# A change to a kernel

A Trainium2 kernel in Tile for eight cores. Each change is traced through the code before it is run; then its result is given, and at the end why.

## The reference

~~~python
import numpy as np
import jax
import jax.numpy as jnp
def _softmax(x, axis=-1):
    return jax.nn.softmax(x, axis=axis)
def _gelu(x):
    return jax.nn.gelu(x, approximate=True)
def _silu(x):
    return jax.nn.silu(x)
def _sigmoid(x):
    return jax.nn.sigmoid(x)
def _layernorm(x, axis=-1, eps=1e-05):
    m = jnp.mean(x, axis=axis, keepdims=True)
    v = jnp.var(x, axis=axis, keepdims=True)
    return (x - m) / jnp.sqrt(v + eps)
def _scatter_add(tgt, idx, src, axis=0):
    return tgt.at[idx].add(src)
def _segment_sum(src, seg, n):
    return jax.ops.segment_sum(src, seg, n)
kernel_name = 'mk_seq_postln_d1_jaxref_r8_237d5a'
def setup_float32(seed: int=0):
    np.random.seed(seed)
    _w = jnp.asarray
    def _L0_attn_setup():
        import jax, jax.numpy as jnp
        import numpy as np
        NEG_INF = -1e+30
        def rotary_pos_emb(x):
            B, T, H, D = x.shape
            exponents = (jnp.arange(0, D, 2)[:D // 2] // D).astype(jnp.float32)
            freqs = 1.0 / jnp.power(jnp.float32(1000.0), exponents)
            theta = jnp.arange(T, dtype=jnp.float32)[:, None] * freqs[None, :]
            cos = jnp.cos(theta)[None, :, None, :]
            sin = jnp.sin(theta)[None, :, None, :]
            xr = x.astype(jnp.float32).reshape(B, T, H, D // 2, 2)
            x0, x1 = (xr[..., 0], xr[..., 1])
            out = jnp.stack([x0 * cos - x1 * sin, x0 * sin + x1 * cos], axis=-1)
            return out.reshape(B, T, H, D).astype(x.dtype)
        def attention_fwd(x, wq, wk, wv, wo, n_heads=32):
            B, T, C = x.shape
            hd = C // n_heads
            xq = (x @ wq.T).reshape(B, T, n_heads, hd)
            xk = (x @ wk.T).reshape(B, T, n_heads, hd)
            xv = (x @ wv.T).reshape(B, T, n_heads, hd)
            xq = rotary_pos_emb(xq)
            xk = rotary_pos_emb(xk)
            scale = hd ** (-0.5)
            scores = jnp.einsum('bqhd,bkhd->bhqk', xq, xk) * scale
            causal = jnp.tril(jnp.ones((T, T), dtype=bool))
            scores = jnp.where(causal[None, None], scores, NEG_INF)
            probs = jax.nn.softmax(scores.astype(jnp.float32), axis=-1).astype(xq.dtype)
            out = jnp.einsum('bhqk,bkhd->bqhd', probs, xv).reshape(B, T, C)
            return out @ wo.T
        key = jax.random.key(0)
        ks = jax.random.split(key, 5)
        B, T, C = (2, 256, 512)
        s = 0.02
        return {'x': jax.random.normal(ks[0], (B, T, C), jnp.float32), 'wq': jax.random.normal(ks[1], (C, C), jnp.float32) * s, 'wk': jax.random.normal(ks[2], (C, C), jnp.float32) * s, 'wv': jax.random.normal(ks[3], (C, C), jnp.float32) * s, 'wo': jax.random.normal(ks[4], (C, C), jnp.float32) * s}
    _L0_attn_in = _L0_attn_setup()
    def _L0_ffn_setup():
        import jax, jax.numpy as jnp
        import numpy as np
        RMS_EPS = 1e-05
        key = jax.random.key(0)
        k1, k2, k3, k4 = jax.random.split(key, 4)
        B, S, H, I = (1, 256, 512, 1792)
        x = jax.random.normal(k1, (B, S, H), dtype=jnp.float32)
        ln_w = jnp.ones((H,), dtype=jnp.float32)
        gate_w = jax.random.normal(k2, (I, H), dtype=jnp.float32) * 0.02
        up_w = jax.random.normal(k3, (I, H), dtype=jnp.float32) * 0.02
        down_w = jax.random.normal(k4, (H, I), dtype=jnp.float32) * 0.02
        return {'x': x, 'ln_w': ln_w, 'gate_w': gate_w, 'up_w': up_w, 'down_w': down_w}
    _L0_ffn_in = _L0_ffn_setup()
    _d = {'L0_attn_x': _L0_attn_in['x'], 'L0_attn_wq': _L0_attn_in['wq'], 'L0_attn_wk': _L0_attn_in['wk'], 'L0_attn_wv': _L0_attn_in['wv'], 'L0_attn_wo': _L0_attn_in['wo'], 'L0_ffn_ln_w': _L0_ffn_in['ln_w'], 'L0_ffn_gate_w': _L0_ffn_in['gate_w'], 'L0_ffn_up_w': _L0_ffn_in['up_w'], 'L0_ffn_down_w': _L0_ffn_in['down_w']}
    _x0 = _d['L0_attn_x']
    _d['L0_attn_x'] = jax.random.normal(jax.random.fold_in(jax.random.key(0), 1), (2, 1024, 512), dtype=_x0.dtype)
    del _x0
    return _d
def reference_float32(L0_attn_x, L0_attn_wq, L0_attn_wk, L0_attn_wv, L0_attn_wo, L0_ffn_ln_w, L0_ffn_gate_w, L0_ffn_up_w, L0_ffn_down_w):
    def _L0_attn_ref(x, wq, wk, wv, wo):
        import jax, jax.numpy as jnp
        import numpy as np
        NEG_INF = -1e+30
        def rotary_pos_emb(x):
            B, T, H, D = x.shape
            exponents = (jnp.arange(0, D, 2)[:D // 2] // D).astype(jnp.float32)
            freqs = 1.0 / jnp.power(jnp.float32(1000.0), exponents)
            theta = jnp.arange(T, dtype=jnp.float32)[:, None] * freqs[None, :]
            cos = jnp.cos(theta)[None, :, None, :]
            sin = jnp.sin(theta)[None, :, None, :]
            xr = x.astype(jnp.float32).reshape(B, T, H, D // 2, 2)
            x0, x1 = (xr[..., 0], xr[..., 1])
            out = jnp.stack([x0 * cos - x1 * sin, x0 * sin + x1 * cos], axis=-1)
            return out.reshape(B, T, H, D).astype(x.dtype)
        def attention_fwd(x, wq, wk, wv, wo, n_heads=32):
            B, T, C = x.shape
            hd = C // n_heads
            xq = (x @ wq.T).reshape(B, T, n_heads, hd)
            xk = (x @ wk.T).reshape(B, T, n_heads, hd)
            xv = (x @ wv.T).reshape(B, T, n_heads, hd)
            xq = rotary_pos_emb(xq)
            xk = rotary_pos_emb(xk)
            scale = hd ** (-0.5)
            scores = jnp.einsum('bqhd,bkhd->bhqk', xq, xk) * scale
            causal = jnp.tril(jnp.ones((T, T), dtype=bool))
            scores = jnp.where(causal[None, None], scores, NEG_INF)
            probs = jax.nn.softmax(scores.astype(jnp.float32), axis=-1).astype(xq.dtype)
            out = jnp.einsum('bhqk,bkhd->bqhd', probs, xv).reshape(B, T, C)
            return out @ wo.T
        return attention_fwd(x, wq, wk, wv, wo)
    def _L0_ffn_ref(x, ln_w, gate_w, up_w, down_w):
        import jax, jax.numpy as jnp
        import numpy as np
        RMS_EPS = 1e-05
        var = jnp.mean(jnp.square(x), axis=-1, keepdims=True)
        nx = x * jax.lax.rsqrt(var + RMS_EPS) * ln_w
        g = jnp.einsum('bsh,ih->bsi', nx, gate_w)
        u = jnp.einsum('bsh,ih->bsi', nx, up_w)
        return jnp.einsum('bsi,hi->bsh', jax.nn.silu(g) * u, down_w)
    x = L0_attn_x
    x = _layernorm(x + _L0_attn_ref(x, L0_attn_wq, L0_attn_wk, L0_attn_wv, L0_attn_wo), axis=-1)
    x = _layernorm(x + _L0_ffn_ref(x, L0_ffn_ln_w, L0_ffn_gate_w, L0_ffn_up_w, L0_ffn_down_w), axis=-1)
    return x
_drawn_inputs = setup_float32
def setup_float32(seed=0):
    import zlib
    import numpy as np
    out = dict(_drawn_inputs(seed))
    spreads = {'L0_ffn_ln_w': (1.0, 0.2)}
    factors = {'L0_attn_wq': 8.0, 'L0_attn_wk': 8.0, 'L0_attn_wv': 3.126, 'L0_attn_wo': 3.157}
    for name, (base, spread) in spreads.items():
        noise = np.random.default_rng([zlib.crc32(name.encode()), seed]).standard_normal(out[name].shape)
        drawn = base * np.exp(spread * noise) if base else spread * noise
        out[name] = jnp.asarray(drawn.astype(out[name].dtype))
    for name, factor in factors.items():
        out[name] = (out[name] * factor).astype(out[name].dtype)
    return out
def setup_inputs():
    return {k: jnp.asarray(v).astype(jnp.bfloat16) for k, v in setup_float32(0).items()}
def reference(**inputs):
    out = reference_float32(**{k: v.astype(jnp.float32) for k, v in inputs.items()})
    return jax.tree.map(lambda v: v.astype(jnp.bfloat16), out)
~~~

## The kernel

This version passes the check below. Parts that the changes do not touch are left out, as marked.

~~~python
from contextlib import ExitStack
import numpy as np
import concourse.bass as bass
from concourse import mybir
BF = mybir.dt.bfloat16
F32 = mybir.dt.float32
I32 = mybir.dt.int32
AF = mybir.ActivationFunctionType
ALU = mybir.AluOpType
AX = mybir.AxisListType
GROUPS = [list(range(8))]
PSUM = bass.MemoryType.PSUM
EPS = 1e-5
NEG = -1e30
SHIFT = 64.0
FLOOR = 72.0
BOUND = 1.05
ROUNDS = ((0, 2), (1, 3))
NW = 256 + 3 * 896
VMASK = ()
KDMA = (1, 2, 3)
CHUNKS = (0, 2, 1, 3)
def input_shard_spec():
    hg = ("core_a", "core_b")
    return {
        "L0_attn_wq": (hg, None),
        "L0_attn_wk": (hg, None),
        "L0_attn_wv": (hg, None),
        "L0_attn_wo": (hg, "hbm"),
        "L0_ffn_ln_w": (hg,),
        "L0_ffn_gate_w": ("hbm", hg),
        "L0_ffn_up_w": ("hbm", hg),
        "L0_ffn_down_w": (hg, "hbm"),
    }
def _tables():
    t = np.arange(1024, dtype=np.float64)
    rows = np.stack([np.cos(t), np.sin(t), -np.sin(t)])
    return np.ascontiguousarray(rows.reshape(3, 8, 128).transpose(2, 0, 1).reshape(128, 24)).astype(np.float32)
class Step:
    def __init__(self, name, eng, dur, deps, fn, acq, rel, lat):
        self.name, self.eng, self.dur, self.deps, self.fn, self.acq, self.rel, self.lat = name, eng, dur, deps, fn, acq, rel, lat
class Plan:
    SYNC = 0.14
    def __init__(self, slots):
        self.slots = dict(slots)
        self.steps = {}
        self.uses = {}
        self.soft = []
        self.bonus = {}
    def add(self, name, eng, dur, deps=(), fn=None, acq=(), rel=(), lat=0.0):
        assert name not in self.steps, name
        eng = eng if isinstance(eng, dict) else {eng: dur}
        for d in deps:
            assert d in self.steps, (name, d)
        self.steps[name] = Step(name, eng, min(eng.values()), tuple(deps), fn, tuple(acq), tuple(rel), lat)
        for k in rel:
            self.uses[k] = self.uses.get(k, 0) + 1
# ... lines 58 to 67 left out
        before = {s.name: list(s.deps) for s in steps}
# ... lines 69 to 127 left out
def kernel(tc, ins, outs):
# ... lines 129 to 134 left out
    with ExitStack() as st:
        cst = st.enter_context(tc.tile_pool(name="cst", bufs=1))
        wk_pool = st.enter_context(tc.tile_pool(name="work", bufs=2))
        pp = st.enter_context(tc.tile_pool(name="probs", bufs=6))
        ps_sc = st.enter_context(tc.tile_pool(name="ps_sc", bufs=2, space=PSUM))
        ps_pv = st.enter_context(tc.tile_pool(name="ps_pv", bufs=1, space=PSUM))
        ps_mm = st.enter_context(tc.tile_pool(name="ps_mm", bufs=3, space=PSUM))
        warm = cst.tile([1, 2], F32, name="warm")
        nc.vector.memset(warm[:], 0.0)
        zer = cst.tile([128, 272], BF, name="zer")
# ... lines 145 to 148 left out
        xt_in = [cst.tile([128, 2, 512], BF, name=f"xin{c}") for c in range(4)]
        wqkv_n = cst.tile([128, 3, 512], BF, name="wqkv_n")
        for i, w in enumerate((wq, wk, wv)):
            nc.scalar.dma_start(out=wqkv_n[:, i, :], in_=w[:, :])
        tab = cst.tile([128, 3, 8], F32, name="tab")
# ... lines 154 to 160 left out
        lnw1 = cst.tile([128, 1], BF, name="lnw1")
        nc.sync.dma_start(out=lnw1[:], in_=lnw[:].rearrange("(p o) -> p o", o=1))
        wo_n = cst.tile([128, 256], BF, name="wo_n")
        nc.sync.dma_start(out=wo_n[:], in_=wo[:, :])
        gu_n = cst.tile([128, 2, 7, 128], BF, name="gu_n")
        nc.sync.dma_start(out=gu_n[:, 0], in_=gw[:, :].rearrange("(n p) c -> p n c", p=128))
        nc.sync.dma_start(out=gu_n[:, 1], in_=uw[:, :].rearrange("(n p) c -> p n c", p=128))
        d_n = cst.tile([128, 896], BF, name="d_n")
        nc.sync.dma_start(out=d_n[:], in_=dw[:, :])
        xres = []
        for r, chs in enumerate(ROUNDS):
            n = len(chs)
            t = cst.tile([64 * n, 512], BF, name=f"xres{r}")
            for b in range(2):
                for i, c in enumerate(chs):
                    o = (b * n + i) * 32
                    nc.sync.dma_start(out=t[o:o + 32, :], in_=x[b, bass.ds(pid * 32 + c * 256, 32), :])
            xres.append(t)
        ident = cst.tile([128, 128], BF, name="ident")
        nc.gpsimd.memset(ident[:], 1.0)
        nc.gpsimd.affine_select(ident[:], ident[:], pattern=[[1, 128]], compare_op=ALU.is_equal, fill=0.0, base=0, channel_multiplier=-1)
        aug = [cst.tile([128, 2, 2, 8, 32], BF, name=f"aug{i}") for i in range(4)]
        KT = cst.tile([128, 2, 4, 1024], BF, name="KT")
        nc.vector.memset(KT[:].rearrange("p a b c -> p (a b c)"), 0.0)
        V = cst.tile([128, 8, 8, 17], BF, name="V")
        def zero_aug(i):
            nc.gpsimd.memset(aug[i][:].rearrange("p a b h d -> p (a b h d)").bitcast(F32), 0.0)
            nc.gpsimd.memset(aug[i][:, :, 1, :, 16:17], 1.0)
        zero_aug(0)
        nc.gpsimd.memset(V[:, :, :, 16:17], 1.0)
        for i in range(1, 4):
            zero_aug(i)
        mskT = cst.tile([128, 2, 128], BF, name="mskT")
        nc.gpsimd.memset(mskT[:], 0.0)
        nc.gpsimd.affine_select(mskT[:], mskT[:], pattern=[[0, 2], [1, 128]], compare_op=ALU.is_ge, fill=NEG, base=0, channel_multiplier=-1)
        mskS = cst.tile([128, 2, 128], BF, name="mskS")
        nc.gpsimd.memset(mskS[:], 0.0)
        nc.gpsimd.affine_select(mskS[:], mskS[:], pattern=[[0, 2], [-1, 128]], compare_op=ALU.is_ge, fill=NEG, base=0, channel_multiplier=1)
        identf = cst.tile([128, 128], F32, name="identf")
        nc.gpsimd.tensor_copy(identf[:], ident[:])
        onesf = cst.tile([8, 128], F32, name="onesf")
        nc.gpsimd.memset(onesf[:], 1.0)
        wT = cst.tile([128, 4, 384], BF, name="wT")
        n2 = cst.tile([128, 8, 16], F32, name="n2")
        QTs = [cst.tile([128, 2, 256], BF, name=f"QT{c}") for c in range(4)]
        QAs = [cst.tile([128, 2, 256], BF, name=f"QA{c}") for c in range(2)]
        flag = cst.tile([1, 1], I32, name="flag")
        wsh = cst.tile([128, NW], BF, name="wsh")
        WT = cst.tile([128, 8, NW], BF, name="WT")
        lw = cst.tile([128, 1], F32, name="lw")
        T = {}
        plan = Plan({"mm": 3, "sc": 2, "pv": 1, "P": 6, "xT": 3, "sq": 4, "A": 3})
        add = plan.add
        def copy(e, o, i):
            (nc.scalar.copy if e == "ACT" else nc.vector.tensor_copy)(o, i)
        def ps_tile(tag, shape, dt, name):
            return {"mm": ps_mm, "sc": ps_sc, "pv": ps_pv}[tag].tile(shape, dt, tag=tag, name=name)
        for nm, t in (("w", 2.6), ("x0", 3.4), ("x1", 4.2), ("x2", 5.0), ("x3", 7.3), ("wo", 5.6), ("g", 6.8), ("u", 8.6), ("d", 9.3)):
            add("ld_" + nm, "DMA_" + nm, t)
        def f(e):
            T["w"] = ps = ps_tile("sc", [128, 4, 4, 128], BF, "ps_w")
            for i in range(3):
                for k in range(4):
                    nc.tensor.transpose(ps[:, i, k, :], wqkv_n[:, i, k * 128:(k + 1) * 128], ident[:])
        add("W", "PE", 1.3, ["ld_w"], f, acq=[("sc", "w")])
        for r in range(2):
            def f(e, r=r):
                copy(e, wT[:, :, r * 128:(r + 1) * 128].rearrange("p k (i m) -> p i k m", i=2),
                     T["w"][:, 0:2].rearrange("p i k (m r) -> p i k m r", r=2)[:, :, :, :, r])
            add(f"We{r}", {"ACT": 0.48, "DVE": 0.6}, 0, ["W"], f, rel=["w"])
        add("We2", {"ACT": 0.48, "DVE": 0.6}, 0, ["W"], lambda e: copy(e, wT[:, :, 256:384], T["w"][:, 2]), rel=["w"])
        for c in range(4):
            def f(e, c=c):
                T["x", c] = ps = ps_tile("mm", [128, 4, 256], BF, f"ps_x{c}")
                for k in range(4):
                    for j in range(2):
                        nc.tensor.transpose(ps[:, k, j * 128:(j + 1) * 128], xt_in[c][:, j, k * 128:(k + 1) * 128], ident[:])
                T["xT", c] = wk_pool.tile([128, 4, 256], BF, tag="xT", bufs=3, name=f"xT{c}")
# ... lines 239 to 243 left out
            for j in range(2):
                blk = 2 * c + j
                def f(e, c=c, j=j, blk=blk, tag=tag):
                    T["q", blk] = pq = ps_tile(tag, [128, 512], F32, f"ps_q{blk}")
                    for k in range(4):
                        nc.tensor.matmul(pq[:, 0:384], T["xT", c][:, k, j * 128:(j + 1) * 128], wT[:, k, :], start=(k == 0), stop=(k == 3))
                add(f"Q{blk}", "PE", 0.8, ["We0", "We1", "We2", f"xE{c}0", f"xE{c}1"], f, acq=[(tag, f"q{blk}")], rel=[f"xT{c}"])
                def f(e, blk=blk):
                    T["A", blk] = wk_pool.tile([128, 256], F32, tag="rotA", bufs=3, name=f"rotA{blk}")
                    nc.scalar.activation(T["A", blk][:], T["q", blk][:, 0:256], AF.Copy, scale=tab[:, 0, blk:blk + 1])
                add(f"A{blk}", "ACT", 0.36, [f"Q{blk}"], f, acq=[("A", f"A{blk}")])
                def f(e, c=c, j=j, blk=blk):
                    pq, A = T["q", blk], T["A", blk]
                    agv = aug[c][:, j].rearrange("p s h d -> p (s h) d")
                    nc.vector.scalar_tensor_tensor(
                        agv[:, :, 0:8], pq[:, 128:256].rearrange("p (m i) -> p m i", i=8), tab[:, 2, blk:blk + 1],
                        A[:, 0:128].rearrange("p (m i) -> p m i", i=8), op0=ALU.mult, op1=ALU.add)
                    nc.vector.scalar_tensor_tensor(
                        agv[:, :, 8:16], pq[:, 0:128].rearrange("p (m i) -> p m i", i=8), tab[:, 1, blk:blk + 1],
                        A[:, 128:256].rearrange("p (m i) -> p m i", i=8), op0=ALU.mult, op1=ALU.add)
                add(f"R{blk}", "DVE", 0.53, [f"A{blk}"], f, rel=[f"q{blk}", f"A{blk}"])
                add(f"V{blk}", {"ACT": 0.16, "DVE": 0.2}, 0, [f"Q{blk}"],
                    lambda e, blk=blk: copy(e, V[:, blk, :, 0:16], T["q", blk][:, 256:384].rearrange("p (h d) -> p h d", h=8)), rel=[f"q{blk}"])
                lo = 0 if c > 1 else 8
                def f(e, c=c, j=j, blk=blk, lo=lo):
                    agv = aug[c][:, j].rearrange("p s h d -> p (s h) d")
                    T["sq", blk] = sq = wk_pool.tile([128, 16, 16], F32, tag="sq", bufs=4, name=f"sq{blk}")
                    nc.gpsimd.tensor_mul(sq[:, lo:, :], agv[:, lo:, 0:16], agv[:, lo:, 0:16])
                add(f"S{blk}", "POOL", 0.4 if lo else 0.65, [f"R{blk}"], f, acq=[("sq", f"sq{blk}")])
                add(f"N{blk}", "DVE", 0.2 if lo else 0.34, [f"S{blk}"],
                    lambda e, blk=blk, lo=lo: nc.vector.tensor_reduce(n2[:, blk, lo:], T["sq", blk][:, lo:, :], axis=AX.X, op=ALU.add),
                    rel=[f"sq{blk}"])
            def f(e, c=c):
                T["k", c] = ps = ps_tile("mm", [128, 2, 256], BF, f"ps_kT{c}")
                for j in range(2):
                    for g in range(2):
                        nc.tensor.transpose(
                            ps[:, g, j * 128:(j + 1) * 128],
                            aug[c][:, j, 1, 4 * g:4 * g + 4, :].rearrange("p h d -> p (h d)"), ident[:])
            add(f"K{c}", "PE", 0.28, [f"R{2 * c}", f"R{2 * c + 1}"], f, acq=[("mm", f"k{c}")])
            if c in KDMA:
                ku = cst.tile([128, 2, 256], BF, name=f"ku{c}")
                add(f"Ku{c}", {"ACT": 0.48, "DVE": 0.33}, 0, [f"K{c}"], lambda e, c=c, ku=ku: copy(e, ku[:], T["k", c][:]), rel=[f"k{c}"])
            for h in range(4):
                if c in KDMA:
                    add(f"Ke{c}_{h}", "SP", 0.06, [f"Ku{c}"],
                        lambda e, c=c, h=h, ku=ku: nc.sync.dma_start(
# ... lines 291 to 294 left out
        def q_transpose(c, nm):
            ps = ps_tile("mm", [128, 2, 256], BF, f"ps_q{nm}{c}")
            for j in range(2):
                for g in range(2):
                    nc.tensor.transpose(
                        ps[:, g, j * 128:(j + 1) * 128],
                        aug[c][:, j, 0, 4 * g:4 * g + 4, :].rearrange("p h d -> p (h d)"), ident[:])
            return ps
        def add_q(c, nm, dst, deps):
            def f(e):
                T["q" + nm, c] = q_transpose(c, nm)
            add(f"Q{nm}{c}", "PE", 0.28, deps, f, acq=[("mm", f"q{nm}{c}")])
            add(f"Q{nm}e{c}", {"ACT": 0.48, "DVE": 0.33}, 0, [f"Q{nm}{c}"], lambda e: copy(e, dst[:], T["q" + nm, c][:]), rel=[f"q{nm}{c}"])
        def head_mm(o, lhsT, rhs, start):
            nc.tensor.matmul(o, lhsT, rhs, start=start, stop=True, skip_group_check=True)
        def k_ready(c):
            return [f"Ke{c}_{h}" for h in range(4)]
        def rowmax_units(c, j):
            nblk = 2 * c + j + 1
            for k0 in range(0, nblk, 4):
                W = 128 * min(4, nblk - k0)
                for gs in ([(0, 1)] if W <= 256 else [(0,), (1,)]):
                    for p in range(2):
                        yield k0, W, 128 * k0 + W == 128 * nblk, gs, p
        def rowmax_mm(sc, QT, j, k0, W, diag, gs, p):
            n = len(gs)
            v = sc[:, :, 0:n * W].rearrange("p e (g w) -> p e g w", g=n)
            if diag:
                for e in range(2):
                    nc.tensor.matmul(v[:, e, :, W - 128:W], ident[:], mskS[:, 0:n, :], start=True, stop=True, skip_group_check=True)
            for i, g in enumerate(gs):
                for e in range(2):
                    head_mm(v[:, e, i, :], QT[:, g, j * 128:(j + 1) * 128], KT[:, g, 2 * p + e, k0 * 128:k0 * 128 + W], not diag)
            return v
        def rowmax_reduce(mx, v, gs, p):
            nc.vector.tensor_reduce(
                mx[:, gs[0]:gs[0] + len(gs), 2 * p:2 * p + 2].rearrange("p g e -> p e g"), v, axis=AX.X, op=ALU.max)
        def lower(c, j, mx):
            nc.vector.tensor_tensor(
                aug[c][:, j, 0, :, 16], aug[c][:, j, 0, :, 16], mx.rearrange("p g h -> p (g h)"), op=ALU.subtract)
        for c in range(2):
            add_q(c, "a", QAs[c], [f"R{2 * c}", f"R{2 * c + 1}"])
            for j in range(2):
                mx = cst.tile([128, 2, 4], F32, name=f"mx{c}{j}")
                names = []
                for u, unit in enumerate(rowmax_units(c, j)):
                    nm = f"m{c}{j}{u}"
                    def f(e, c=c, j=j, unit=unit, nm=nm):
                        T[nm] = rowmax_mm(ps_tile("sc", [128, 2, 512], F32, nm), QAs[c], j, *unit)
                    cols = len(unit[3]) * unit[1] * 2
                    add("M" + nm, "PE", 0.13 * (1 + unit[2]) + cols / 1950 - 0.1, [f"Qae{c}"] + [n for i in range(c + 1) for n in k_ready(i)], f, acq=[("sc", nm)])
                    add("X" + nm, "DVE", 0.07 + cols / 960, ["M" + nm],
                        lambda e, nm=nm, mx=mx, unit=unit: rowmax_reduce(mx, T[nm], *unit[3:]), rel=[nm])
                    names.append("X" + nm)
                add(f"L{c}{j}", "DVE", 0.08, names, lambda e, c=c, j=j, mx=mx: lower(c, j, mx))
            add_q(c, "b", QTs[c], [f"L{c}0", f"L{c}1"])
        def small(name, shape, dt=F32):
            return cst.tile(shape, dt, name=name)
        kh, km, kd, nq, sd = small("kh", [128, 8]), small("km", [8, 1]), small("kd", [8, 8]), small("nq", [128, 4, 8]), small("sd", [128, 4, 8], I32)
        smx, mn, m1 = small("smx", [128, 2, 2, 8]), small("mn", [128, 1]), small("m1", [1, 1])
        add("B0", "DVE", 0.14, [f"N{b}" for b in range(8)],
            lambda e: nc.vector.tensor_reduce(kh[:], n2[:, :, 8:16].rearrange("p b h -> p h b"), axis=AX.X, op=ALU.max))
        def f(e):
            T["pk"] = ps_tile("mm", [8, 128], F32, "ps_k")
            nc.tensor.transpose(T["pk"][:], kh[:], identf[:])
        add("B1", "PE", 0.2, ["B0"], f, acq=[("mm", "pk")])
        def f(e):
            nc.vector.reduce_max(km[:], T["pk"][:], axis=AX.X)
            nc.vector.tensor_scalar(kd[:], identf[0:8, 0:8], km[:], None, op0=ALU.mult)
        add("B2", "DVE", 0.45, ["B1"], f, rel=["pk"])
        def f(e):
            T["pb"] = ps_tile("mm", [128, 8], F32, "ps_kb")
            nc.tensor.matmul(T["pb"][:], onesf[:], kd[:], start=True, stop=True)
        add("B3", "PE", 0.15, ["B2"], f, acq=[("mm", "pb")])
        def f(e):
            nc.vector.tensor_tensor(nq[:], n2[:, 4:8, 0:8], T["pb"][:].unsqueeze(1).to_broadcast([128, 4, 8]), op=ALU.mult)
            nc.vector.tensor_scalar(sd[:], nq[:].bitcast(I32), 0.5, float(0x1FBD1DF5), op0=ALU.mult, op1=ALU.add)
            for c in (2, 3):
                nc.vector.tensor_scalar(
                    aug[c][:, :, 0, :, 16], sd[:, 2 * c - 4:2 * c - 2, :].bitcast(F32), -BOUND, 4.0 * SHIFT, op0=ALU.mult, op1=ALU.add)
        add("B4", "DVE", 0.6, ["B3"], f, rel=["pb"])
        for c in (2, 3):
            add_q(c, "b", QTs[c], ["B4"])
        for p in range(2):
            def f(e, p=p):
                T["ps", p] = ps = ps_tile("sc", [128, 2, 512], F32, f"ps_s{p}")
                for o in range(8):
                    QT, j, g = QTs[2 + o // 4], o // 2 % 2, o % 2
                    for i in range(2):
                        head_mm(ps[:, i, o * 32:o * 32 + 32], QT[:, g, j * 128:(j + 1) * 128], KT[:, g, 2 * p + i, 0:32], True)
            add(f"B5{p}", "PE", 0.42, ["Qbe2", "Qbe3"] + k_ready(0), f, acq=[("sc", f"ps{p}")])
            add(f"B6{p}", "DVE", 0.6, [f"B5{p}"],
                lambda e, p=p: nc.vector.tensor_reduce(
                    smx[:, p], T["ps", p][:, :, 0:256].rearrange("p e (a k) -> p e a k", k=32), axis=AX.X, op=ALU.max),
                rel=[f"ps{p}"])
        add("B7", "DVE", 0.1, ["B60", "B61"],
            lambda e: nc.vector.tensor_reduce(mn[:], smx[:].rearrange("p a e b -> p (a e b)"), axis=AX.X, op=ALU.min))
        def f(e):
            T["pm"] = ps_tile("mm", [1, 128], F32, "ps_m")
            nc.tensor.transpose(T["pm"][:], mn[:], identf[:])
        add("B8", "PE", 0.15, ["B7"], f, acq=[("mm", "pm")])
        def f(e):
            nc.vector.tensor_reduce(m1[:], T["pm"][:], axis=AX.X, op=ALU.min)
            nc.vector.tensor_scalar(flag[:], m1[:], -4.0 * FLOOR, None, op0=ALU.is_lt)
        add("B9", "DVE", 0.4, ["B8"], f, rel=["pm"])
        ENG = mybir.EngineType
        def f(e):
            need = nc.values_load(flag[:], engines=[ENG.PE, ENG.DVE], min_val=0, max_val=1)
            with tc.If(need > 0):
                sc = ps_tile("sc", [128, 2, 512], F32, "sc_if")
                mxs = cst_if.tile([128, 2, 2, 4], F32, name="mx_if")
                for c in (2, 3):
                    for j in range(2):
                        for unit in rowmax_units(c, j):
                            rowmax_reduce(mxs[:, min(unit[0], 1)], rowmax_mm(sc, QTs[c], j, *unit), *unit[3:])
                        nc.vector.tensor_max(mxs[:, 0], mxs[:, 0], mxs[:, 1])
                        lower(c, j, mxs[:, 0])
                    nc.vector.tensor_copy(QTs[c][:], q_transpose(c, "f")[:])
        cst_if = cst
        add("IFv", "DVE", 1.5, ["B9"], None)
        add("IF", "PE", 1.7, ["B9"], f, acq=[("sc", "if"), ("mm", "if2")], rel=["if", "if2"])
        add("IFe", "DVE", 0.3, ["IF", "IFv"], None)
        def woT(k):
            return WT[:, :, 0:256].rearrange("p (n h) (a c) -> p h a n c", h=2, a=2)[:, k // 2, k % 2]
        def guT(s, k, i):
            o = 256 + s * 896 + (i % 7) * 128
            return WT[:, 2 * k + i // 7, o:o + 128]
        def dT(i):
            o = 2048 + (i % 7) * 128
            return WT[:].rearrange("p (n h) f -> p h n f", h=2)[:, i // 7, :, o:o + 128]
        add("lw", "POOL", 0.1, ["ld_wo"], lambda e: nc.gpsimd.tensor_copy(lw[:], lnw1[:]))
        def add_w(nm, n, src, o, scale, dep):
            def f(e):
                T["w" + nm] = ps = ps_tile("mm", [128, n * 128], BF, "ps_w" + nm)
                for i in range(n):
                    nc.tensor.transpose(ps[:, i * 128:(i + 1) * 128], src(i), ident[:])
            add("w" + nm, "PE", 0.07 * n, [dep], f, acq=[("mm", "w" + nm)])
            def f(e):
                if e == "ACT":
                    nc.scalar.activation(wsh[:, o:o + n * 128], T["w" + nm][:], AF.Copy, scale=scale)
                else:
                    nc.vector.tensor_scalar(wsh[:, o:o + n * 128], T["w" + nm][:], scale, None, op0=ALU.mult)
            add("we" + nm, {"ACT": 0.06 + n * 0.108, "DVE": 0.06 + n * 0.08}, 0, ["w" + nm, "lw"], f, rel=["w" + nm])
# ... lines 438 to 441 left out
        send = [cst.tile([128, 8, len(cs), 32], BF, name=f"send{r}") for r, cs in enumerate(ROUNDS)]
        recv = [cst.tile([128, 8, len(cs), 32], BF, name=f"recv{r}") for r, cs in enumerate(ROUNDS)]
        osb = [cst.tile([64 * len(cs), 512], BF, name=f"osb{r}") for r, cs in enumerate(ROUNDS)]
        gath = [[cst.tile([64 * len(cs), 8, 256], BF, name=f"gath{r}{h}") for h in range(2)] for r, cs in enumerate(ROUNDS)]
        cc_box = []
        def exchange_weights(e):
            cc = cc_box[0]
            inc = cc.remote_dma_broadcast_einops(WT[:], wsh[:], remote_sem=cc.sems[2], repeat="R p f -> S p R f")
            cc.wait_inc(cc.sems[2], inc, acquire=[WT[:]])
        def exchange_in(r):
            cc = cc_box[0]
            inc = cc.remote_dma_broadcast_einops(
                recv[r][:].rearrange("p s c t -> p s (c t)"), send[r][:].rearrange("p s c t -> p s (c t)"),
                remote_sem=cc.sems[r], rearrange="R p S t -> S p R t")
            cc.wait_inc(cc.sems[r], inc, acquire=[recv[r][:]])
        def exchange_out(r, h):
            cc = cc_box[0]
            sem = cc.sems[3 + 2 * r + h]
            inc = cc.remote_dma_broadcast_einops(gath[r][h][:], osb[r][:, h * 256:(h + 1) * 256], remote_sem=sem, repeat="R p f -> S p R f")
            cc.wait_inc(sem, inc, acquire=[gath[r][h][:]])
            n = len(ROUNDS[r])
            for b in range(2):
                for i, c in enumerate(ROUNDS[r]):
                    o = (b * n + i) * 32
                    nc.sync.dma_start(
                        out=out[b, c * 256:(c + 1) * 256, h * 256:(h + 1) * 256].rearrange("(s t) f -> t s f", t=32),
                        in_=gath[r][h][o:o + 32, :, :])
        add("wx", "POOL", 0.1, ["weo", "weg", "weu", "wed"], exchange_weights, lat=18.5)
        def scores(c, kp, g, ps):
            diag = kp == c
            scs = [ps_tile("sc", [128, 2, 512], F32, f"sc{c}_{kp}_{g}_{p}") for p in ps]
            if diag and c not in VMASK:
                for sc in scs:
                    for e in range(2):
                        nc.tensor.matmul(
                            sc[:, e, :].rearrange("p (a b) -> p a b", a=2)[:, :, 0:128], ident[:], mskT[:],
                            start=True, stop=True, skip_group_check=True)
            for i in range(2):
                kb = 2 * kp + i
                q0 = 128 if (diag and i == 1) else 0
                for p, sc in zip(ps, scs):
                    for e in range(2):
                        head_mm(sc[:, e, i * 256:i * 256 + 256 - q0], KT[:, g, 2 * p + e, kb * 128:kb * 128 + 128], QTs[c][:, g, q0:256], not diag or c in VMASK)
            return scs
        def add_attention(c):
            gate = [f"Qbe{c}"] + (["IF", "IFe"] if c > 1 else [])
            last = None
            exps = T.setdefault("exps", [])
            for kp in [c] + list(range(c)):
                diag = kp == c
                W = 384 if diag else 512
                for g in range(2):
                    for ps in [(0,), (1,)]:
                        nm = f"{c}{kp}{g}{ps[0]}"
                        def f(e, kp=kp, g=g, ps=ps):
                            for p, sc in zip(ps, scores(c, kp, g, ps)):
                                T["s", c, kp, g, p] = sc
                        prev = [T["last_s"]] if "last_s" in T else []
                        T["last_s"] = "s" + nm
                        add("s" + nm, "PE", 0.4 if diag and c in VMASK else 0.66 if diag else 0.53, gate + prev + k_ready(kp) + k_ready(c), f,
                            acq=[("sc", f"s{c}{kp}{g}{p}") for p in ps])
                        for p in ps:
                            key = f"{c}{kp}{g}{p}"
                            def f(e, kp=kp, g=g, p=p, W=W):
                                T["P", c, kp, g, p] = P = pp.tile([128, 2, 512], BF, tag="P", name=f"P{c}_{kp}_{g}_{p}")
                                nc.scalar.activation(P[:, :, 0:W], T["s", c, kp, g, p][:, :, 0:W], AF.Exp, scale=0.25)
                            if exps:
                                plan.soft.append((exps[-1], "e" + key))
                            exps.append("e" + key)
                            src = "s" + nm
                            if diag and c in VMASK:
                                def mk(e, kp=kp, g=g, p=p):
                                    v = T["s", c, kp, g, p][:].rearrange("p e (a b) -> p e a b", a=2)[:, :, :, 0:128]
                                    nc.vector.tensor_tensor(v, v, mskT[:].unsqueeze(1).to_broadcast([128, 2, 2, 128]), op=ALU.add)
                                src = "k" + key
                                add(src, "DVE", 0.6, ["s" + nm], mk)
                            add("e" + key, "ACT", 0.05 + 2 * W / 1200, [src], f, acq=[("P", "P" + key)], rel=["s" + key])
                            def f(e, kp=kp, g=g, p=p, diag=diag):
                                P, pv = T["P", c, kp, g, p], T["pv", c]
                                for i in range(2):
                                    for h in range(2):
                                        hd = 4 * g + 2 * p + h
                                        for q in range(2):
                                            if diag and i == 1 and q == 0:
                                                continue
                                            col = i * 256 + (0 if (diag and i == 1) else q * 128)
                                            nc.tensor.matmul(
                                                pv[:, q, hd, :], P[:, h, col:col + 128], V[:, 2 * kp + i, hd, :],
                                                start=False, stop=True, skip_group_check=True)
                            if last is None:
                                def z(e):
                                    T["pv", c] = pv = ps_tile("pv", [128, 2, 8, 17], F32, f"pv{c}")
                                    nc.tensor.matmul(pv[:].rearrange("p a b d -> p (a b d)"), zer[:, 0:128], zer[:], start=True, stop=True, skip_group_check=True)
                                add(f"z{c}", "PE", 0.14, gate, z, acq=[("pv", f"pv{c}")])
                                last = []
                            add("v" + key, "PE", 0.15 if diag else 0.19, ["e" + key, f"z{c}", f"V{2 * kp}", f"V{2 * kp + 1}"], f, rel=["P" + key])
                            last.append("v" + key)
            r = [c in cs for cs in ROUNDS].index(True)
            O = cst.tile([128, 2, 8, 16], BF, name=f"O{c}")
            rec = cst.tile([128, 2, 8], F32, name=f"rec{c}")
            def f(e):
                pv = T["pv", c]
                nc.vector.reciprocal(rec[:], pv[:, :, :, 16])
                nc.vector.tensor_tensor(O[:], pv[:, :, :, 0:16], rec[:].unsqueeze(3).to_broadcast([128, 2, 8, 16]), op=ALU.mult)
            add(f"f{c}", "DVE", 0.65, last, f, rel=[f"pv{c}"])
            def f(e):
                T["o", c] = po = ps_tile("mm", [128, 8, 32], BF, f"ps_o{c}")
                for q in range(2):
                    nc.tensor.transpose(po[:, 4 * q:4 * q + 4, :].rearrange("p s t -> p (s t)"), O[:, q].rearrange("p h d -> p (h d)"), ident[:])
            add(f"ft{c}", "PE", 0.14, [f"f{c}"], f, acq=[("mm", f"o{c}")])
            add(f"fe{c}", {"ACT": 0.27, "DVE": 0.2}, 0, [f"ft{c}"],
                lambda e: copy(e, send[r][:, :, ROUNDS[r].index(c), :], T["o", c][:]), rel=[f"o{c}"])
        def stats(ps, T, n, nm):
            sts = wk_pool.tile([128, 6], F32, tag="st" + nm[:1], name="st" + nm)
            nc.vector.bn_stats(sts[0:T], ps)
            mv = wk_pool.tile([128, 2], F32, tag="mv" + nm[:1], name="mv" + nm)
            nc.vector.bn_aggr(mv[0:T], sts[0:T])
            w = wk_pool.tile([128, 4, n], F32, tag="ve" + nm[:1], name="ve" + nm)[0:T]
# ... lines 560 to 569 left out
        def add_ffn(r):
# ... lines 571 to 573 left out
            W = {}
            add(f"xi{r}", "POOL", 0.1, [f"fe{c}" for c in ROUNDS[r]], lambda e: exchange_in(r), lat=1.7)
            def f(e):
                W["y"] = py = ps_tile("mm", [128, 512], F32, f"ps_y{r}")
                nc.tensor.matmul(py[0:Tn], ident[0:Tn, 0:Tn], xres[r][:], start=True, stop=False)
                for k in range(4):
                    nc.tensor.matmul(py[0:Tn], recv[r][:, 2 * k:2 * k + 2].rearrange("p b c t -> p (b c t)"), woT(k), start=False, stop=(k == 3))
            add(f"y{r}", "PE", 1.35, [f"xi{r}", "wx"], f, acq=[("mm", f"y{r}")])
            def f(e):
                W["r"], W["m"] = stats(W["y"][0:Tn], Tn, 2, f"a{r}")
            add(f"sa{r}", "DVE", 2.52, [f"y{r}"], f)
            nx = cst.tile([Tn, 512], BF, name=f"nx{r}")
            x1 = cst.tile([Tn, 512], BF, name=f"x1{r}")
            nb = cst.tile([Tn, 2], F32, name=f"nb{r}")
# ... lines 588 to 595 left out
            def f(e):
                W["t"] = pt = ps_tile("mm", [128, 4, Tn], BF, f"ps_nx{r}")
                for k in range(4):
                    nc.tensor.transpose(pt[:, k, :], nx[:, k * 128:(k + 1) * 128], ident[0:Tn, 0:Tn])
            add(f"nt{r}", "PE", 0.25, [f"nxa{r}", f"nxb{r}"], f, acq=[("mm", f"nt{r}")])
            nxT = cst.tile([128, 4, Tn], BF, name=f"nxT{r}")
            add(f"ne{r}", {"ACT": 0.06 + Tn / 300, "DVE": 0.07 + Tn / 480}, 0, [f"nt{r}"], lambda e: copy(e, nxT[:], W["t"][:]), rel=[f"nt{r}"])
            aT = cst.tile([128, 14, Tn], BF, name=f"aT{r}")
# ... lines 604 to 606 left out
            for i0 in range(0, 14, step):
# ... lines 608 to 610 left out
                    def f(e, s=s, nm=nm, i0=i0, m=m):
                        W[nm, i0] = pg = ps_tile("mm", [128, step, Tn], F32, f"ps_{nm}{r}{i0}")
                        for i in range(m):
                            for k in range(4):
                                nc.tensor.matmul(pg[:, i, :], guT(s, k, i0 + i), nxT[:, k, :], start=(k == 0), stop=(k == 3))
                    add(nm + k_, "PE", mmt * 4 * m, [f"ne{r}", "wx"] + ([f"g{k_}"] if s else []), f, acq=[("mm", nm + k_)])
                def f(e, i0=i0, m=m):
                    W["th", i0] = th = wk_pool.tile([128, step, Tn], F32, tag="th", bufs=3, name=f"th{r}{i0}")
                    nc.scalar.activation(th[:, 0:m], W["g", i0][:, 0:m], AF.Tanh, scale=0.5)
                add("th" + k_, "ACT", 0.05 + m * Tn / 1200, ["g" + k_], f)
                def f(e, i0=i0, m=m):
                    th = W["th", i0]
                    nc.vector.scalar_tensor_tensor(th[:, 0:m], th[:, 0:m], 1.0, W["g", i0][:, 0:m], op0=ALU.add, op1=ALU.mult)
# ... lines 624 to 628 left out
                def f(e, gi=gi, i0=i0, m=m):
                    if gi == 0:
                        W["y2"] = ps_tile("mm", [128, 512], F32, f"ps_y2{r}")
                        nc.tensor.matmul(W["y2"][0:Tn], ident[0:Tn, 0:Tn], x1[:], start=True, stop=False)
                    for i in range(i0, i0 + m):
                        nc.tensor.matmul(W["y2"][0:Tn], aT[:, i, :], dT(i), start=False, stop=(i == 13))
                deps = ["au" + k_, f"x1{r}", "u" + groups[-1][2]] + ([f"d{r}_{gi - 1}"] if gi else [])
                add(f"d{r}_{gi}", "PE", 0.265 * (m + (gi == 0)), deps, f, acq=[("mm", f"y2{r}")] if gi == 0 else [])
            def f(e):
                W["r2"], W["m2"] = stats(W["y2"][0:Tn], Tn, 1, f"b{r}")
                nc.vector.tensor_scalar(nb[:, 1:2], W["r2"], W["m2"], -1.0, op0=ALU.mult, op1=ALU.mult)
# ... lines 640 to 650 left out
        with tc.collective(replica_groups=GROUPS, shared_outs=[t[:] for t in recv + gath[0] + gath[1] + [WT]], sems=7) as cc:
            cc_box.append(cc)
            order = plan.order()
            with tc.manual_schedule(engines={ENG.PE, ENG.Activation, ENG.DVE, ENG.Pool}):
                dm = ps_pv.tile([128, 272], F32, tag="pv", name="dummy")
# ... lines 656 to 661 left out
~~~

## The check

Each version is built for the chip and then run in the instruction-level simulator with its race detector on. The run must end, and the outputs must be finite and agree with the reference within bounds. A version can fail by a data race, a semaphore race, a deadlock, NaN or inf, wrong values, a read of memory that it has not written, or a refusal by the build. The simulator fills memory that was never written with NaN and refuses most reads of bytes that still belong to an earlier tile. Tile gives a tile its slot at its first write; tiles of one tag take their slots in the order in which the code first writes them, while other ready work may be reordered; a deadlock over slots is found when the kernel is built.

## Change 1, to the kernel above

~~~diff
--- before.py
+++ after.py
@@ -17,8 +17,9 @@
 BOUND = 1.05
 ROUNDS = ((0, 2), (1, 3))
 NW = 256 + 3 * 896
-VMASK = ()
-KDMA = (1, 2, 3)
+PMASK = ()
+KDMA = ()
+PM_ENG = {"POOL": 1.0, "DVE": 0.4}
 CHUNKS = (0, 2, 1, 3)
 def input_shard_spec():
     hg = ("core_a", "core_b")
@@ -193,6 +194,9 @@
         mskT = cst.tile([128, 2, 128], BF, name="mskT")
         nc.gpsimd.memset(mskT[:], 0.0)
         nc.gpsimd.affine_select(mskT[:], mskT[:], pattern=[[0, 2], [1, 128]], compare_op=ALU.is_ge, fill=NEG, base=0, channel_multiplier=-1)
+        mskP = cst.tile([128, 2, 128], BF, name="mskP")
+        nc.gpsimd.memset(mskP[:], 3e38)
+        nc.gpsimd.affine_select(mskP[:], mskP[:], pattern=[[0, 2], [1, 128]], compare_op=ALU.is_ge, fill=0.0, base=0, channel_multiplier=-1)
         mskS = cst.tile([128, 2, 128], BF, name="mskS")
         nc.gpsimd.memset(mskS[:], 0.0)
         nc.gpsimd.affine_select(mskS[:], mskS[:], pattern=[[0, 2], [-1, 128]], compare_op=ALU.is_ge, fill=NEG, base=0, channel_multiplier=1)
@@ -203,7 +207,7 @@
         wT = cst.tile([128, 4, 384], BF, name="wT")
         n2 = cst.tile([128, 8, 16], F32, name="n2")
         QTs = [cst.tile([128, 2, 256], BF, name=f"QT{c}") for c in range(4)]
-        QAs = [cst.tile([128, 2, 256], BF, name=f"QA{c}") for c in range(2)]
+        QAs = [cst.tile([128, 2, 256], BF, name="QA0")]
         flag = cst.tile([1, 1], I32, name="flag")
         wsh = cst.tile([128, NW], BF, name="wsh")
         WT = cst.tile([128, 8, NW], BF, name="WT")
@@ -264,7 +268,7 @@
                 add(f"R{blk}", "DVE", 0.53, [f"A{blk}"], f, rel=[f"q{blk}", f"A{blk}"])
                 add(f"V{blk}", {"ACT": 0.16, "DVE": 0.2}, 0, [f"Q{blk}"],
                     lambda e, blk=blk: copy(e, V[:, blk, :, 0:16], T["q", blk][:, 256:384].rearrange("p (h d) -> p h d", h=8)), rel=[f"q{blk}"])
-                lo = 0 if c > 1 else 8
+                lo = 0 if c > 0 else 8
                 def f(e, c=c, j=j, blk=blk, lo=lo):
                     agv = aug[c][:, j].rearrange("p s h d -> p (s h) d")
                     T["sq", blk] = sq = wk_pool.tile([128, 16, 16], F32, tag="sq", bufs=4, name=f"sq{blk}")
@@ -332,7 +336,7 @@
         def lower(c, j, mx):
             nc.vector.tensor_tensor(
                 aug[c][:, j, 0, :, 16], aug[c][:, j, 0, :, 16], mx.rearrange("p g h -> p (g h)"), op=ALU.subtract)
-        for c in range(2):
+        for c in range(1):
             add_q(c, "a", QAs[c], [f"R{2 * c}", f"R{2 * c + 1}"])
             for j in range(2):
                 mx = cst.tile([128, 2, 4], F32, name=f"mx{c}{j}")
@@ -350,8 +354,8 @@
             add_q(c, "b", QTs[c], [f"L{c}0", f"L{c}1"])
         def small(name, shape, dt=F32):
             return cst.tile(shape, dt, name=name)
-        kh, km, kd, nq, sd = small("kh", [128, 8]), small("km", [8, 1]), small("kd", [8, 8]), small("nq", [128, 4, 8]), small("sd", [128, 4, 8], I32)
-        smx, mn, m1 = small("smx", [128, 2, 2, 8]), small("mn", [128, 1]), small("m1", [1, 1])
+        kh, km, kd, nq, sd = small("kh", [128, 8]), small("km", [8, 1]), small("kd", [8, 8]), small("nq", [128, 6, 8]), small("sd", [128, 6, 8], I32)
+        smx, mn, m1 = small("smx", [128, 2, 2, 12]), small("mn", [128, 1]), small("m1", [1, 1])
         add("B0", "DVE", 0.14, [f"N{b}" for b in range(8)],
             lambda e: nc.vector.tensor_reduce(kh[:], n2[:, :, 8:16].rearrange("p b h -> p h b"), axis=AX.X, op=ALU.max))
         def f(e):
@@ -367,25 +371,25 @@
             nc.tensor.matmul(T["pb"][:], onesf[:], kd[:], start=True, stop=True)
         add("B3", "PE", 0.15, ["B2"], f, acq=[("mm", "pb")])
         def f(e):
-            nc.vector.tensor_tensor(nq[:], n2[:, 4:8, 0:8], T["pb"][:].unsqueeze(1).to_broadcast([128, 4, 8]), op=ALU.mult)
+            nc.vector.tensor_tensor(nq[:], n2[:, 2:8, 0:8], T["pb"][:].unsqueeze(1).to_broadcast([128, 6, 8]), op=ALU.mult)
             nc.vector.tensor_scalar(sd[:], nq[:].bitcast(I32), 0.5, float(0x1FBD1DF5), op0=ALU.mult, op1=ALU.add)
-            for c in (2, 3):
+            for c in (1, 2, 3):
                 nc.vector.tensor_scalar(
-                    aug[c][:, :, 0, :, 16], sd[:, 2 * c - 4:2 * c - 2, :].bitcast(F32), -BOUND, 4.0 * SHIFT, op0=ALU.mult, op1=ALU.add)
-        add("B4", "DVE", 0.6, ["B3"], f, rel=["pb"])
-        for c in (2, 3):
+                    aug[c][:, :, 0, :, 16], sd[:, 2 * c - 2:2 * c, :].bitcast(F32), -BOUND, 4.0 * SHIFT, op0=ALU.mult, op1=ALU.add)
+        add("B4", "DVE", 0.7, ["B3"], f, rel=["pb"])
+        for c in (1, 2, 3):
             add_q(c, "b", QTs[c], ["B4"])
         for p in range(2):
             def f(e, p=p):
                 T["ps", p] = ps = ps_tile("sc", [128, 2, 512], F32, f"ps_s{p}")
-                for o in range(8):
-                    QT, j, g = QTs[2 + o // 4], o // 2 % 2, o % 2
+                for o in range(12):
+                    QT, j, g = QTs[1 + o // 4], o // 2 % 2, o % 2
                     for i in range(2):
                         head_mm(ps[:, i, o * 32:o * 32 + 32], QT[:, g, j * 128:(j + 1) * 128], KT[:, g, 2 * p + i, 0:32], True)
-            add(f"B5{p}", "PE", 0.42, ["Qbe2", "Qbe3"] + k_ready(0), f, acq=[("sc", f"ps{p}")])
-            add(f"B6{p}", "DVE", 0.6, [f"B5{p}"],
+            add(f"B5{p}", "PE", 0.63, ["Qbe1", "Qbe2", "Qbe3"] + k_ready(0), f, acq=[("sc", f"ps{p}")])
+            add(f"B6{p}", "DVE", 0.87, [f"B5{p}"],
                 lambda e, p=p: nc.vector.tensor_reduce(
-                    smx[:, p], T["ps", p][:, :, 0:256].rearrange("p e (a k) -> p e a k", k=32), axis=AX.X, op=ALU.max),
+                    smx[:, p], T["ps", p][:, :, 0:384].rearrange("p e (a k) -> p e a k", k=32), axis=AX.X, op=ALU.max),
                 rel=[f"ps{p}"])
         add("B7", "DVE", 0.1, ["B60", "B61"],
             lambda e: nc.vector.tensor_reduce(mn[:], smx[:].rearrange("p a e b -> p (a e b)"), axis=AX.X, op=ALU.min))
@@ -403,11 +407,12 @@
             with tc.If(need > 0):
                 sc = ps_tile("sc", [128, 2, 512], F32, "sc_if")
                 mxs = cst_if.tile([128, 2, 2, 4], F32, name="mx_if")
-                for c in (2, 3):
+                for c in (1, 2, 3):
                     for j in range(2):
                         for unit in rowmax_units(c, j):
                             rowmax_reduce(mxs[:, min(unit[0], 1)], rowmax_mm(sc, QTs[c], j, *unit), *unit[3:])
-                        nc.vector.tensor_max(mxs[:, 0], mxs[:, 0], mxs[:, 1])
+                        if c > 1:
+                            nc.vector.tensor_max(mxs[:, 0], mxs[:, 0], mxs[:, 1])
                         lower(c, j, mxs[:, 0])
                     nc.vector.tensor_copy(QTs[c][:], q_transpose(c, "f")[:])
         cst_if = cst
@@ -460,17 +465,18 @@
             inc = cc.remote_dma_broadcast_einops(gath[r][h][:], osb[r][:, h * 256:(h + 1) * 256], remote_sem=sem, repeat="R p f -> S p R f")
             cc.wait_inc(sem, inc, acquire=[gath[r][h][:]])
             n = len(ROUNDS[r])
-            for b in range(2):
-                for i, c in enumerate(ROUNDS[r]):
+            for i, c in enumerate(ROUNDS[r]):
+                for b in range(2):
+                    q = nc.scalar if r == len(ROUNDS) - 1 and b else nc.sync
                     o = (b * n + i) * 32
-                    nc.sync.dma_start(
+                    q.dma_start(
                         out=out[b, c * 256:(c + 1) * 256, h * 256:(h + 1) * 256].rearrange("(s t) f -> t s f", t=32),
                         in_=gath[r][h][o:o + 32, :, :])
         add("wx", "POOL", 0.1, ["weo", "weg", "weu", "wed"], exchange_weights, lat=18.5)
         def scores(c, kp, g, ps):
             diag = kp == c
             scs = [ps_tile("sc", [128, 2, 512], F32, f"sc{c}_{kp}_{g}_{p}") for p in ps]
-            if diag and c not in VMASK:
+            if diag and c not in PMASK:
                 for sc in scs:
                     for e in range(2):
                         nc.tensor.matmul(
@@ -481,10 +487,10 @@
                 q0 = 128 if (diag and i == 1) else 0
                 for p, sc in zip(ps, scs):
                     for e in range(2):
-                        head_mm(sc[:, e, i * 256:i * 256 + 256 - q0], KT[:, g, 2 * p + e, kb * 128:kb * 128 + 128], QTs[c][:, g, q0:256], not diag or c in VMASK)
+                        head_mm(sc[:, e, i * 256:i * 256 + 256 - q0], KT[:, g, 2 * p + e, kb * 128:kb * 128 + 128], QTs[c][:, g, q0:256], not diag or c in PMASK)
             return scs
         def add_attention(c):
-            gate = [f"Qbe{c}"] + (["IF", "IFe"] if c > 1 else [])
+            gate = [f"Qbe{c}"] + (["IF", "IFe"] if c > 0 else [])
             last = None
             exps = T.setdefault("exps", [])
             for kp in [c] + list(range(c)):
@@ -498,7 +504,7 @@
                                 T["s", c, kp, g, p] = sc
                         prev = [T["last_s"]] if "last_s" in T else []
                         T["last_s"] = "s" + nm
-                        add("s" + nm, "PE", 0.4 if diag and c in VMASK else 0.66 if diag else 0.53, gate + prev + k_ready(kp) + k_ready(c), f,
+                        add("s" + nm, "PE", 0.4 if diag and c in PMASK else 0.66 if diag else 0.53, gate + prev + k_ready(kp) + k_ready(c), f,
                             acq=[("sc", f"s{c}{kp}{g}{p}") for p in ps])
                         for p in ps:
                             key = f"{c}{kp}{g}{p}"
@@ -508,14 +514,17 @@
                             if exps:
                                 plan.soft.append((exps[-1], "e" + key))
                             exps.append("e" + key)
-                            src = "s" + nm
-                            if diag and c in VMASK:
+                            add("e" + key, "ACT", 0.05 + 2 * W / 1200, ["s" + nm], f, acq=[("P", "P" + key)], rel=["s" + key])
+                            src = "e" + key
+                            if diag and c in PMASK:
                                 def mk(e, kp=kp, g=g, p=p):
-                                    v = T["s", c, kp, g, p][:].rearrange("p e (a b) -> p e a b", a=2)[:, :, :, 0:128]
-                                    nc.vector.tensor_tensor(v, v, mskT[:].unsqueeze(1).to_broadcast([128, 2, 2, 128]), op=ALU.add)
+                                    v = T["P", c, kp, g, p][:].rearrange("p e (a b) -> p e a b", a=2)[:, :, :, 0:128]
+                                    if e == "DVE":
+                                        nc.vector.tensor_tensor(v, v, mskP[:].unsqueeze(1).to_broadcast([128, 2, 2, 128]), op=ALU.min)
+                                    else:
+                                        nc.gpsimd.affine_select(v, v, pattern=[[0, 2], [0, 2], [1, 128]], compare_op=ALU.is_ge, fill=0.0, base=0, channel_multiplier=-1)
                                 src = "k" + key
-                                add(src, "DVE", 0.6, ["s" + nm], mk)
-                            add("e" + key, "ACT", 0.05 + 2 * W / 1200, [src], f, acq=[("P", "P" + key)], rel=["s" + key])
+                                add(src, PM_ENG, 0, ["e" + key], mk)
                             def f(e, kp=kp, g=g, p=p, diag=diag):
                                 P, pv = T["P", c, kp, g, p], T["pv", c]
                                 for i in range(2):
@@ -534,7 +543,7 @@
                                     nc.tensor.matmul(pv[:].rearrange("p a b d -> p (a b d)"), zer[:, 0:128], zer[:], start=True, stop=True, skip_group_check=True)
                                 add(f"z{c}", "PE", 0.14, gate, z, acq=[("pv", f"pv{c}")])
                                 last = []
-                            add("v" + key, "PE", 0.15 if diag else 0.19, ["e" + key, f"z{c}", f"V{2 * kp}", f"V{2 * kp + 1}"], f, rel=["P" + key])
+                            add("v" + key, "PE", 0.15 if diag else 0.19, [src, f"z{c}", f"V{2 * kp}", f"V{2 * kp + 1}"], f, rel=["P" + key])
                             last.append("v" + key)
             r = [c in cs for cs in ROUNDS].index(True)
             O = cst.tile([128, 2, 8, 16], BF, name=f"O{c}")
~~~

### Trace

1. Inventory, in diff order.
   - Constants: `VMASK` becomes `PMASK = ()`, `KDMA = ()`, and `PM_ENG` is new.
   - New constant tile `mskP` [128,2,128] bf16.
   - `QAs` shrinks to one tile.
   - `lo = 0` now for c=1.
   - The exact row-max loop runs for c=0 only.
   - `nq`, `sd` are [128,6,8] and `smx` is [128,2,2,12].
   - B4, B5, B6 cover c=1..3.
   - The `If` body covers c=1..3, with `tensor_max` only for c>1.
   - The output DMA loops are swapped, and some go on `nc.scalar`.
   - The gate for c=1 gains `IF`, `IFe`.
   - The mask step moves after the exp, and `v` depends on `src`.

2. `KDMA = ()`. The `if c in KDMA` arms vanish, so no `ku{c}` tile and no `Ku{c}` step is made. Does anything still name them? `k_ready(c)` names only `Ke{c}_{h}`. The other arm already served c=0, which the old `KDMA` did not contain. Its body is partly left out, so its use for c=1..3 is not judged beyond that. The removed path was PSUM → `ku` → DMA → `KT`, and its waits go with the DMA. The readers of `KT` outside the `If` body are still listed after `Ke{c}_{h}`.

3. `mskP`. 3e38 is finite in bf16. GpSimd writes SBUF only, which is legal. Its only reader sits under `c in PMASK`, which is never true. It costs 512 B per partition, while one `QA` (1024 B) and three `ku` tiles (1024 B each) go away. SBUF use falls.

4. Masking with `PMASK` empty. `diag and c not in PMASK` is true for all diagonals, so the mask matmul is issued as before. In bank e, `start=True` writes columns 0:128 and 256:384. The head matmul for i=0 has start False on 0:256. Columns 0:128 add to the mask, and 128:256 have clear bits and are overwritten. For i=1, q0=128, so columns 256:384 add. The Trainium skill states this rule for PSUM written bits: add where set, overwrite where clear. `src` is `"e" + key`, so `v` waits on the exp as before, and `rel=["s" + key]` is unchanged. The closure `mk` is never made.

5. Norms for c=1. Do blocks 2 and 3 have Q norms? `lo = 0 if c > 0 else 8`, so `S2`, `S3` write `sq[:, 0:]` and `N2`, `N3` write `n2[:, blk, 0:]`. Blocks 0 and 1 still write only 8:16. B4 reads `n2[:, 2:8, 0:8]`, all written, and B0 waits for all eight N steps. B0 reads 8:16 of all blocks. No unwritten byte is read.

6. B4 shapes. `nq` is 6×8, and `pb` is broadcast to [128,6,8] with one PSUM input and one SBUF input. The `sd` slices are 0:2 for c=1, 2:4 for c=2 and 4:6 for c=3. With offset 2 in `n2` they are blocks 2–3, 4–5 and 6–7, as needed. The output `aug[c][:, :, 0, :, 16]` is [128,2,8], the same shape. Column 16 was zeroed by `zero_aug(1)` and is overwritten here. `Qb1` is added once, since the first loop now stops at c=0, so the assert on names holds. `Qa1` and `L1x` have no remaining reader, because the gate is `Qbe1`.

7. B5 and B6. For o=0..3, `QTs[1]`; 4..7, `QTs[2]`; 8..11, `QTs[3]`. The last column range is 352:384, inside 512 fp32, so each `i` stays in its own bank. Each matmul is a whole group, so a later `start=True` clears bits but no data. B6 reads 0:384 as 12×32 into `smx[:, p]` = [128,2,12]. B5 waits on `Qbe1`, `Qbe2`, `Qbe3`. The first 32 keys are causally visible to queries 256 and up, so the probe is valid for c=1.

8. Values for c=1. The exponent becomes score − 1.05·bound + 64, at most about e^64, finite in fp32 and bf16. The constant cancels in the quotient. Can rows underflow? Score scale: q and k entries have deviation about 3.6, norms about 14.5, and a typical bound is about 90. The best of 32 scores is about 26, giving about −4. A very large q gives around −45, and below −72 the flag sends the row to the exact path. Sums near e^-72 are still normal fp32. Precision matches that of chunks 2 and 3.

9. `If` body for c=1. `rowmax_units(1, 0)` has nblk=3, k0=0, W=384. j=1 has nblk=4, W=512. Both take gs (0,) then (1,), p=0,1, so `mxs[:, 0]` is fully written and `mxs[:, 1]` is not. The unwritten half would be a fault in `tensor_max`, but `if c > 1` skips it. For c=2, nblk=5: k0=0 gives W=512, and k0=4 gives index `min(4, 1)` = 1 with W=128, filling `mxs[:, 1]`. For c=3, nblk=7 or 8 fills both as well.

10. Slots in the `If`. The plan takes one `sc` and one `mm` slot. The body now makes three `q_transpose` tiles rather than two. Does the third starve? Each is read by the `tensor_copy` right after it and is then dead, so its slot can serve the next. Whether the block can be held up for a third `mm` slot is not settled here. Names are `ps_qf1..3`, distinct.

11. K readiness at `IF`. Its deps are `["B9"]`, and B5 lists only `k_ready(0)`. Could `Ke3_h` be emitted after `IF`? If so, the fallback would compute maxima over zero keys. The printed deps do not exclude it, and `order` is left out. It matters only when the flag is 1, which step 8 makes unlikely, and the shift would still cancel in the quotient unless the sums underflowed.

12. Gate. `s1...` and `z1` now wait for `IF`, `IFe`, so `QTs[1]` is final before use. Cycle check: `IF` rests on B9 through B0, which rest on projections and norms, none of which needs attention. The `sc` slots used by `mc0` units and B5 are released by DVE steps that do not need attention either.

13. Output DMAs. With r=1 and b=1 the DMA goes on ACT, a hardware queue where plain copies are allowed. It reads `gath[1][h]` after `wait_inc(..., acquire=[gath[r][h][:]])`, and Tile tracks the reader on whichever engine it is. Offsets o = (b·2+i)·32 are 0, 64, 32, 96, covering each row group once, and destinations are disjoint. Does an ACT wait make a cycle between cores? Half h needs only `osb` half h, sent before that wait in program order, and no send of half 0 depends on a half-0 arrival. ACT may stall before later work, with no cycle. The exact steps around `exchange_out` are left out.

14. Weighing. No certain fault is found. The riskiest new access is the c=1 read of `mxs` and `n2` bytes that were formerly unwritten. `if c > 1` and `lo = 0 if c > 0 else 8` close it. Residual risk lies in the third `mm` tile inside the `If`, the ACT-issued DMA, and lines not printed. The forecast is a pass.

Verdict before the run: it passes the check (chance of passing: 80 in 100).

### Result

The version passed the check.

## Why change 1 passed

A near version produced NaN or inf:

~~~text
concourse.bass_interp.WorkerFailure: Worker process crashed during simulation: 5 (exit code 1), 7 (exit code 1)
Worker 5 raised bass_rust.NonfiniteError: dt.float32@sc1_1_0_0_1052_set:[[1024, 128], [512, 2], [1, 384]]_acted has 2 nonfinite elements, 0.002034505208333333%
(The other workers' errors are in this exception's `raised`, and on stderr.)
~~~

From that version to this one:

~~~diff
--- before.py
+++ after.py
@@ -18,5 +18,5 @@
 ROUNDS = ((0, 2), (1, 3))
 NW = 256 + 3 * 896
-PMASK = (1, 2, 3)
+PMASK = ()
 KDMA = ()
 PM_ENG = {"POOL": 1.0, "DVE": 0.4}
~~~

The risk is the order of causal mask and exponential. With `PMASK = ()`, `if diag and c not in PMASK` still lets `mskT` put -1e30 under every future key before `AF.Exp`, so those keys give 0.

The near version had `PMASK = (1, 2, 3)`: diagonal tiles of chunks 1 to 3 went through the exponential unmasked, and the mask came afterwards on `P`. Its message names `sc1_1_0_0`, the chunk 1 diagonal, [128, 2, 384], with 2 nonfinite of 98304 elements after the activation.

The likely route is the fallback. Under the norm bound, `-BOUND` and `4.0 * SHIFT` with scale 0.25 keep every key's exponent at about 64 or less, masked or not, which is finite. Inside `tc.If(need > 0)`, however, `rowmax_mm` adds `mskS`, so `lower` subtracts the maximum over visible keys only. Visible exponents then top out near 0, while a future key may stand more than about 88 above and overflow. The message does not print the flag on workers 5 and 7, so that link is inferred.

The rule comes from the code and the message: a shift taken over visible keys bounds only visible keys, and the exponential's output is checked before any later mask.

On a chip. No chip run of this version is shown, and a pass in the simulator leaves that open.

The trace in hindsight. The forecast was right. Step 4 decided it by showing that the mask matmul stays before the exponential, but it never asked why that order matters, and step 14 names other accesses as the riskiest.

Step 8, "below -72 the flag sends the row to the exact path": false. `flag` is one value per core, and the `If` body redoes every row of chunks 1, 2 and 3.

Step 11 calls a flag of 1 something "which step 8 makes unlikely". That was a guess, and the near version's overflow suggests the fallback ran on worker 5; worker 7 also crashed, but its error is not printed.

Steps 2, 11 and 13 lean on left-out lines. The pass settles the build and slot doubts of steps 10 and 13 for this simulator; step 11's ordering doubt is settled only as far as the check exercised it.

To carry over. When a causal mask moves from before the exponential to after it, check that the subtracted shift bounds the masked keys too, on every path that sets the shift, including a rarely taken fallback.
